# A change to a kernel

A Trainium2 kernel in Tile for eight cores. Each change is traced through the code before it is run; then its result is given, and at the end why.

## The inputs

From the reference program:

~~~python
kernel_name = 'mk_recurrent_d1_jaxref_r4_28ca3b'
~~~

The reference program's inputs, by name, type and shape, before any split over the cores:

~~~text
L0_attn_input_tensor: bfloat16 [2, 4096, 256]
L0_attn_Wx: bfloat16 [512, 256]
L0_attn_Wz: bfloat16 [512, 256]
L0_attn_conv_w: bfloat16 [512, 1, 4]
L0_attn_conv_b: bfloat16 [512]
L0_attn_Wb: bfloat16 [512, 512]
L0_attn_Wc: bfloat16 [512, 512]
L0_attn_Wdt: bfloat16 [8, 512]
L0_attn_b_dt: bfloat16 [8]
L0_attn_log_a: bfloat16 [8]
L0_attn_d_param: bfloat16 [8]
L0_attn_gn_w: bfloat16 [512]
L0_attn_gn_b: bfloat16 [512]
L0_attn_Wout: bfloat16 [256, 512]
L0_ffn_Wr: bfloat16 [256, 8]
L0_ffn_br: bfloat16 [8]
L0_ffn_W_up: bfloat16 [4, 256, 682]
L0_ffn_b_up: bfloat16 [4, 682]
L0_ffn_W_down: bfloat16 [8, 682, 256]
L0_ffn_b_down: bfloat16 [8, 256]
~~~

## The kernel

This version passes the check below.

~~~python
import ml_dtypes
import numpy as np
import concourse.bass as bass
from concourse import mybir
BF = mybir.dt.bfloat16
F32 = mybir.dt.float32
I32 = mybir.dt.int32
ALU = mybir.AluOpType
ACT = mybir.ActivationFunctionType
AX = mybir.AxisListType.X
ET = mybir.EngineType
R = 8
T = 1024
C = 8
D = 256
F = 682
NG = 4
E = 8
CAP = 64
KTOP = 1024
GROUPS = [list(range(8))]
FT = [(i * 128, min(128, F - i * 128)) for i in range(6)]
def input_shard_spec():
    return {}
def _consts():
    k = np.arange(128)
    ident = np.eye(128)
    tri = (k[:, None] <= k[None, :])
    strict = (k[:, None] > k[None, :])
    ones = np.ones((128, 128))
    blk = (k[:, None] // 64 == k[None, :] // 64)
    iota = np.broadcast_to(k[None, :], (128, 128))
    neg = np.where(k[:, None] > k[None, :], -1e30, 0.0)
    return np.concatenate([ident, tri, strict, ones, blk, iota, neg], axis=1).astype(ml_dtypes.bfloat16)
def _flags():
    out = np.zeros((8, 16), np.float32)
    for r in range(8):
        out[r, 0] = float(r % 4 != 0)
        for q in range(8):
            out[r, 1 + q] = float(q // 4 == r // 4)
        for q in range(3):
            out[r, 9 + q] = float(q < r % 4)
    return out
def kernel(tc, ins, outs):
    nc = tc.nc
    ins = {k: a[:] for k, a in ins.items()}
    out = outs[0][:]
    v, s, g, pe = nc.vector, nc.scalar, nc.gpsimd, nc.tensor
    x = ins["L0_attn_input_tensor"].rearrange("b l d -> (b l) d")
    cst_d = nc.inline_tensor(_consts(), name="kconsts")
    flg_d = nc.inline_tensor(_flags(), name="kflags")
    pid = nc.sync.partition_id()
    pidv = nc.vector.partition_id()
    with (
        tc.sbuf_pool(name="w", bufs=1) as W,
        tc.sbuf_pool(name="t2", bufs=2) as P2,
        tc.psum_pool(name="pb", bufs=2) as PB,
        tc.psum_pool(name="pm", bufs=3) as PM,
        tc.psum_pool(name="pq", bufs=1) as PQ,
        tc.manual_schedule(engines={ET.PE, ET.Activation, ET.DVE}),
    ):
        def big(dt=F32):
            return PB.tile([128, 1024], dt, name="big", tag="big")
        def md(shape, dt=F32):
            return PM.tile(shape, dt, name="md", tag="md")
        def bc(ap, shape):
            return ap.to_broadcast(shape)
        xt = W.tile([128, C, D], BF, name="xt")
        xh = W.tile([3, D], BF, name="xh")
        cst = W.tile([128, 7, 128], BF, name="cst")
        flg = W.tile([128, 16], F32, name="flg")
        s.preload_act_table_set("natural_log_exp_and_others")
        for i in range(4):
            nc.sync.dma_start(out=xt[:, 2 * i:2 * i + 2],
                              in_=x[bass.ds(pid * T + 256 * i, 256), :].rearrange("(c p) d -> p c d", p=128))
        nc.scalar.dma_start(out=cst[:], in_=cst_d[:, :].rearrange("p (a b) -> p a b", a=7))
        ident, tri, strict, ones, blk, iota, neg = (cst[:, i, :] for i in range(7))
        def loadw(name, t, p, q):
            w = W.tile([128, t, p], BF, name=name, tag=name)
            q.dma_start(out=w[:], in_=ins["L0_attn_" + name].rearrange("(t p) d -> p t d", p=128))
            return w
        wr = W.tile([128, 2, 8], BF, name="wr")
        nc.scalar.dma_start(out=wr[:], in_=ins["L0_ffn_Wr"].rearrange("(t p) e -> p t e", p=128))
        def brd(key, n):
            t = W.tile([128, n], BF, name="b_" + key)
            nc.sync.dma_start(out=t[:], in_=ins[key].unsqueeze(0).to_broadcast([128, n]))
            return t
        Wx = loadw("Wx", 4, 256, nc.scalar)
        nc.sync.dma_start(out=xh[:], in_=x[bass.ds(((pid + 7) % 8) * T + (T - 3), 3), :])
        nc.sync.dma_start(out=flg[:], in_=flg_d[bass.ds(pid, 1), :].to_broadcast([128, 16]))
        br_b = brd("L0_ffn_br", 8)
        cw = W.tile([128, 4, 4], BF, name="cw")
        nc.sync.dma_start(out=cw[:], in_=ins["L0_attn_conv_w"].rearrange("(t p) o k -> p t (o k)", p=128))
        vec = W.tile([12, 128], BF, name="vec")
        for i, key in enumerate(("conv_b", "gn_w", "gn_b")):
            nc.sync.dma_start(out=vec[4 * i:4 * i + 4, :], in_=ins["L0_attn_" + key].rearrange("(t p) -> t p", p=128))
        Wb = loadw("Wb", 4, 512, nc.sync)
        Wc = loadw("Wc", 4, 512, nc.sync)
        Wdt = W.tile([8, 512], BF, name="Wdt")
        nc.sync.dma_start(out=Wdt[:], in_=ins["L0_attn_Wdt"])
        bdt_b = brd("L0_attn_b_dt", 8)
        la_b = brd("L0_attn_log_a", 8)
        dp_b = brd("L0_attn_d_param", 8)
        Wz = loadw("Wz", 4, 256, nc.sync)
        Wo = W.tile([128, 2, 512], BF, name="Wo")
        nc.sync.dma_start(out=Wo[:], in_=ins["L0_attn_Wout"].rearrange("(t p) d -> p t d", p=128))
        bup = W.tile([4, F], BF, name="bup")
        nc.sync.dma_start(out=bup[:], in_=ins["L0_ffn_b_up"])
        Wu = W.tile([128, NG, 2, F], BF, name="Wu")
        for gi in range(NG):
            nc.sync.dma_start(out=Wu[:, gi], in_=ins["L0_ffn_W_up"][gi].rearrange("(t p) f -> p t f", p=128))
        Wd = W.tile([128, NG, 6, 2, D], BF, name="Wd", tag="Wd")
        for e in range(E):
            src = ins["L0_ffn_W_down"][e]
            nc.sync.dma_start(out=Wd[:, e // 2, 0:5, e % 2, :], in_=src[0:640].rearrange("(t p) d -> p t d", p=128))
            nc.sync.dma_start(out=Wd[0:42, e // 2, 5, e % 2, :], in_=src[640:682])
        nc.sync.dma_start(out=Wd[42:43, :, 5], in_=ins["L0_ffn_b_down"].rearrange("(g a) d -> g a d", a=2).unsqueeze(0))
        eps = W.tile([128, 1], F32, name="eps")
        v.memset(eps[:], 1e-5)
        def rsqrt(dst, var):
            s.activation(out=dst, in_=var, func=ACT.Ln, bias=eps[0:dst.shape[0], :])
            s.activation(out=dst, in_=dst, func=ACT.Exp, scale=-0.5)
        st = W.tile([128, C, 6], F32, name="st")
        mv = W.tile([128, C, 2], F32, name="mv")
        rstd = W.tile([128, C], F32, name="rstd")
        xn = W.tile([128, C, D], BF, name="xn")
        xT = W.tile([128, 2, T], BF, name="xT", tag="xT")
        xnT = W.tile([128, 2, T + 3], BF, name="xnT")
        pk = [big(BF), big(BF)]
        for c in range(C):
            for k in range(2):
                pe.transpose(pk[k][:, c * 128:(c + 1) * 128], xt[:, c, k * 128:(k + 1) * 128], ident)
            v.bn_stats(out=st[:, c], in_=xt[:, c])
            v.bn_aggr(out=mv[:, c], in_=st[:, c])
        for k in range(2):
            s.copy(out=xT[:, k], in_=pk[k][:])
        rsqrt(rstd[:], mv[:, :, 1])
        sth = W.tile([3, 6], F32, name="sth")
        mvh = W.tile([3, 2], F32, name="mvh")
        rsh = W.tile([3, 1], F32, name="rsh")
        xnh = W.tile([3, D], BF, name="xnh")
        v.bn_stats(out=sth[:], in_=xh[:])
        v.bn_aggr(out=mvh[:], in_=sth[:])
        rsqrt(rsh[:], mvh[:, 1:2])
        pr = md([128, C, 8])
        for c in range(C):
            for k in range(2):
                pe.matmul(pr[:, c], lhsT=xT[:, k, c * 128:(c + 1) * 128], rhs=wr[:, k], start=k == 0, stop=k == 1)
        pcs = md([128, 8])
        for k in range(2):
            pe.matmul(pcs[:], lhsT=ones, rhs=wr[:, k], start=k == 0, stop=k == 1)
        csum = W.tile([128, 8], F32, name="csum")
        v.tensor_copy(out=csum[:], in_=pcs[:])
        lg = W.tile([128, C, 8], F32, name="lg")
        lt = W.tile([128, C, 8], F32, name="lt")
        v.tensor_tensor(out=lt[:], in0=bc(mv[:, :, 0:1], [128, C, 8]), in1=bc(csum[:].unsqueeze(1), [128, C, 8]), op=ALU.mult)
        v.tensor_tensor(out=lg[:], in0=pr[:], in1=lt[:], op=ALU.subtract)
        v.tensor_tensor(out=lg[:], in0=lg[:], in1=bc(rstd[:].unsqueeze(2), [128, C, 8]), op=ALU.mult)
        v.tensor_tensor(out=lg[:], in0=lg[:], in1=bc(br_b[:].unsqueeze(1), [128, C, 8]), op=ALU.add)
        mx = W.tile([128, C], F32, name="mx")
        v.tensor_reduce(out=mx[:], in_=lg[:], axis=AX, op=ALU.max)
        v.tensor_tensor(out=lg[:], in0=lg[:], in1=bc(mx[:].unsqueeze(2), [128, C, 8]), op=ALU.subtract)
        s.activation(out=lg[:], in_=lg[:], func=ACT.Exp)
        sx = W.tile([128, C], F32, name="sx")
        for c in range(C):
            v.tensor_scalar(out=xn[:, c], in0=xt[:, c], scalar1=mv[:, c, 0:1], scalar2=rstd[:, c:c + 1],
                            op0=ALU.subtract, op1=ALU.mult)
        v.tensor_reduce(out=sx[:], in_=lg[:], axis=AX, op=ALU.add)
        v.reciprocal(out=sx[:], in_=sx[:])
        sc = W.tile([128, E, C], F32, name="sc")
        v.tensor_tensor(out=sc[:], in0=lg[:].rearrange("p c e -> p e c"),
                        in1=bc(sx[:].unsqueeze(1), [128, E, C]), op=ALU.mult)
        rs = W.tile([128, R, C], F32, name="rs")
        with tc.collective(replica_groups=GROUPS, shared_outs=[rs[:]], sems=1, stream="a") as cc:
            n = cc.remote_dma_broadcast_einops(rs[:], sc[:], remote_sem=cc.sems[0], rearrange="R p S f -> S p R f")
            cc.wait_inc(cc.sems[0], n, acquire=[rs[:]])
        v.tensor_scalar(out=rsh[:], in0=rsh[:], scalar1=flg[0:3, 0:1], scalar2=None, op0=ALU.mult)
        v.tensor_scalar(out=xnh[:], in0=xh[:], scalar1=mvh[:, 0:1], scalar2=rsh[:], op0=ALU.subtract, op1=ALU.mult)
        def copy(eng, dst, src):
            (s.copy if eng is s else eng.tensor_copy)(out=dst, in_=src)
        def transw(name, w, nt, kt, eng):
            o = W.tile([128, kt, nt * 128], BF, name=name + "T", tag={"Wo": "diag", "Wc": "xT"}.get(name, name + "T"))
            per = 1024 // (nt * 128)
            for k0 in range(0, kt, per):
                p = big(BF)
                for kk in range(per):
                    for t in range(nt):
                        pe.transpose(p[:, (kk * nt + t) * 128:(kk * nt + t + 1) * 128],
                                     w[:, t, (k0 + kk) * 128:(k0 + kk + 1) * 128], ident)
                copy(eng, o[:, k0:k0 + per].rearrange("p a b -> p (a b)"), p[:])
            return o
        WxT = transw("Wx", Wx, 4, 2, s)
        vecT = W.tile([128, 12], F32, name="vecT")
        p = md([128, 12], BF)
        pe.transpose(p[:], vec[:], ident[0:12, 0:12])
        s.copy(out=vecT[:], in_=p[:])
        cwf = W.tile([128, 16], F32, name="cwf")
        s.copy(out=cwf[:], in_=cw[:].rearrange("p t k -> p (t k)"))
        diag = W.tile([128, 16, 128], BF, name="diag")
        for i in range(16):
            g.tensor_scalar(out=diag[:, i], in0=ident, scalar1=cwf[:, i:i + 1], scalar2=None, op0=ALU.mult)
        for k in range(2):
            p = big(BF)
            for c in range(C):
                pe.transpose(p[:, c * 128:(c + 1) * 128], xn[:, c, k * 128:(k + 1) * 128], ident)
            v.tensor_copy(out=xnT[:, k, 3:3 + T], in_=p[:])
        p = md([128, 2, 4], BF)
        for k in range(2):
            pe.transpose(p[:, k, 0:3], xnh[:, k * 128:(k + 1) * 128], ident[0:3, 0:3])
        v.tensor_copy(out=xnT[:, :, 0:3], in_=p[:, :, 0:3])
        onesf = W.tile([128, 128], F32, name="onesf")
        v.memset(onesf[:], 1.0)
        cand = W.tile([128, 1], I32, name="cand")
        v.memset(cand[:], 1 << 29)
        junk = W.tile([128, R * C], BF, name="junk")
        rsf = rs[:].rearrange("p r c -> p (r c)")
        srch = {"b": 30, "cand": cand, "cnt": None}
        def compare():
            cnt = P2.tile([128, 1], F32, name="cnt")
            v.tensor_scalar(out=junk[:], in0=rsf, scalar1=srch["cand"][:].bitcast(F32), scalar2=0.0, op0=ALU.is_ge,
                            op1=ALU.add, accum_out=cnt[:])
            srch["cnt"] = cnt
        def tick():
            if srch["b"] < 0:
                return
            if srch["b"] == 30:
                compare()
                srch["b"] = 29
                return
            b = srch["b"]
            pc = PQ.tile([128, 1], F32, name="pc")
            pe.matmul(pc[:], lhsT=onesf[:], rhs=srch["cnt"][:], start=True, stop=True)
            m = P2.tile([128, 1], I32, name="m")
            v.tensor_scalar(out=m[:], in0=pc[:], scalar1=float(KTOP), scalar2=float(1 << b), op0=ALU.is_lt, op1=ALU.mult)
            nb = (1 << (b - 1)) if b else 0
            c2 = W.tile([128, 1], I32, name="cand%d" % b)
            v.scalar_tensor_tensor(out=c2[:], in0=m[:], scalar=nb, in1=srch["cand"][:], op0=ALU.bitwise_or, op1=ALU.bitwise_xor)
            srch["cand"] = c2
            srch["b"] = b - 1
            if b:
                compare()
        xp = W.tile([128, 4, T + 3], BF, name="xp", tag="xp")
        ph = md([128, 4, 4])
        for t in range(4):
            for k in range(2):
                pe.matmul(ph[:, t, 0:3], lhsT=WxT[:, k, t * 128:(t + 1) * 128], rhs=xnT[:, k, 0:3], start=k == 0, stop=k == 1)
        v.tensor_copy(out=xp[:, :, 0:3], in_=ph[:, :, 0:3])
        for t in range(4):
            p = big()
            for k in range(2):
                for n in range(2):
                    pe.matmul(p[:, n * 512:(n + 1) * 512], lhsT=WxT[:, k, t * 128:(t + 1) * 128],
                              rhs=xnT[:, k, 3 + n * 512:3 + (n + 1) * 512], start=k == 0, stop=k == 1)
            copy(v if t % 2 == 0 else s, xp[:, t, 3:], p[:])
        WbT = transw("Wb", Wb, 4, 4, s)
        xc = W.tile([128, 4, T], BF, name="xc")
        for t in range(4):
            p = big()
            for k in range(4):
                for n in range(2):
                    pe.matmul(p[:, n * 512:(n + 1) * 512], lhsT=diag[:, t * 4 + k],
                              rhs=xp[:, t, n * 512 + k:n * 512 + k + 512], start=k == 0, stop=k == 3)
            s.activation(out=xc[:, t], in_=p[:], func=ACT.Silu, bias=vecT[:, t:t + 1])
            tick()
        WdtT = W.tile([128, 4, 8], BF, name="WdtT")
        p = md([128, 4, 8], BF)
        for k in range(4):
            pe.transpose(p[:, k], Wdt[:, k * 128:(k + 1) * 128], ident[0:8, 0:8])
        v.tensor_copy(out=WdtT[:], in_=p[:])
        WcT = transw("Wc", Wc, 4, 4, v)
        tick()
        s.preload_act_table_set("natural_log_exp_and_others")
        pd = md([128, C, 8])
        for c in range(C):
            for k in range(4):
                pe.matmul(pd[:, c], lhsT=xc[:, k, c * 128:(c + 1) * 128], rhs=WdtT[:, k], start=k == 0, stop=k == 3)
        dr = W.tile([128, C, 8], F32, name="dr")
        v.tensor_tensor(out=dr[:], in0=pd[:], in1=bc(bdt_b[:].unsqueeze(1), [128, C, 8]), op=ALU.add)
        da = W.tile([128, C, 8], F32, name="da")
        s.activation(out=da[:], in_=dr[:], func=ACT.Abs)
        s.activation(out=da[:], in_=da[:], func=ACT.Exp, scale=-1.0)
        s.activation(out=da[:], in_=da[:], func=ACT.Ln, bias=1.0)
        ea = W.tile([128, 8], F32, name="ea")
        s.activation(out=ea[:], in_=la_b[:], func=ACT.Exp)
        BT = W.tile([128, 4, T], BF, name="BT", tag="BT")
        CT = W.tile([128, 4, T], BF, name="CT", tag="CT")
        def proj(wt, dst, t, eng):
            p = big()
            for k in range(4):
                for n in range(2):
                    pe.matmul(p[:, n * 512:(n + 1) * 512], lhsT=wt[:, k, t * 128:(t + 1) * 128],
                              rhs=xc[:, k, n * 512:(n + 1) * 512], start=k == 0, stop=k == 3)
            copy(eng, dst[:, t], p[:])
        proj(WbT, BT, 0, s)
        tick()
        dt_ = W.tile([128, C, 8], F32, name="dt_")
        v.scalar_tensor_tensor(out=dt_[:].rearrange("p c h -> p (c h)"), in0=dr[:].rearrange("p c h -> p (c h)"), scalar=0.0,
                               in1=da[:].rearrange("p c h -> p (c h)"), op0=ALU.max, op1=ALU.add)
        adt = W.tile([128, C, 8], BF, name="adt")
        v.scalar_tensor_tensor(out=adt[:], in0=dt_[:], scalar=-1.0, in1=bc(ea[:].unsqueeze(1), [128, C, 8]),
                               op0=ALU.mult, op1=ALU.mult)
        prem = md([128, 2, C * 8])
        for i, m_ in enumerate((strict, tri)):
            pe.matmul(prem[:, i], lhsT=m_, rhs=adt[:].rearrange("p c h -> p (c h)"), start=True, stop=True)
        wd = W.tile([128, C, 8], F32, name="wd")
        wdb = W.tile([128, C, 8], F32, name="wdb")
        ebias = W.tile([128, C, 8], F32, name="ebias")
        v.tensor_scalar(out=ebias[:], in0=dt_[:], scalar1=1e-37, scalar2=None, op0=ALU.max)
        s.activation(out=ebias[:], in_=ebias[:], func=ACT.Ln)
        s.activation(out=wd[:].rearrange("p c h -> p (c h)"), in_=prem[:, 0], func=ACT.Exp)
        v.tensor_tensor(out=ebias[:].rearrange("p c h -> p (c h)"), in0=ebias[:].rearrange("p c h -> p (c h)"), in1=prem[:, 1], op=ALU.subtract)
        v.tensor_tensor(out=wdb[:], in0=wd[:], in1=dt_[:], op=ALU.mult)
        proj(WbT, BT, 1, v)
        tick()
        proj(WbT, BT, 2, s)
        tick()
        proj(WbT, BT, 3, v)
        tick()
        proj(WcT, CT, 0, s)
        tick()
        ecum = W.tile([128, 4, T], BF, name="ecum", tag="ecum")
        ctot = W.tile([128, 4, C], F32, name="ctot")
        for t in range(4):
            p = big()
            for c in range(C):
                for o in (0, 64):
                    pe.matmul(p[o:o + 64, c * 128:(c + 1) * 128], lhsT=bc(adt[:, c, 2 * t + o // 64:2 * t + o // 64 + 1], [128, 64]),
                              rhs=tri, start=True, stop=True)
            s.activation(out=ecum[:, t], in_=p[:], func=ACT.Exp)
            v.tensor_copy(out=ctot[:, t], in_=p[:].rearrange("p (c i) -> p c i", c=C)[:, :, 127])
            tick()
            if t < 3:
                proj(WcT, CT, t + 1, (v, s, v)[t])
                tick()
        estart = W.tile([128, 4, C + 1], F32, name="estart")
        v.memset(estart[:, :, 0], 0.0)
        for c in range(C):
            v.tensor_tensor(out=estart[:, :, c + 1], in0=estart[:, :, c], in1=ctot[:, :, c], op=ALU.add)
        s.activation(out=estart[:], in_=estart[:], func=ACT.Exp)
        dch = W.tile([128, 4, C], F32, name="dch")
        s.activation(out=dch[:], in_=ctot[:], func=ACT.Exp)
        Cl = ecum
        for t in range(4):
            v.tensor_tensor(out=Cl[:, t], in0=CT[:, t], in1=ecum[:, t], op=ALU.mult)
        tick()
        dsel = W.tile([128, 4], F32, name="dsel")
        dpv = dp_b[:].rearrange("p (t a) -> p a t", a=2)
        v.tensor_copy(out=dsel[0:64], in_=dpv[0:64, 0])
        v.tensor_copy(out=dsel[64:128], in_=dpv[64:128, 1])
        dgd = W.tile([128, 4, 128], BF, name="dgd")
        for t in range(4):
            v.tensor_scalar(out=dgd[:, t], in0=ident, scalar1=dsel[:, t:t + 1], scalar2=None, op0=ALU.mult)
        tick()
        ysb = W.tile([128, 4, T], BF, name="ysb")
        Cg = W.tile([128, 4, T], BF, name="Cg", tag="xp")
        st_ = {"S": None, "Sb": None}
        ctxs = {}
        ems = {}
        def ssd_st(c):
            cs = slice(c * 128, (c + 1) * 128)
            p = big()
            for h in range(8):
                t, o = h // 2, (h % 2) * 64
                pe.matmul(p[:, o * 8 + t * 128:o * 8 + (t + 1) * 128], lhsT=BT[o:o + 64, t, cs], rhs=CT[o:o + 64, t, cs],
                          start=True, stop=True)
            Em = ems[c]
            v.tensor_tensor(out=Em[:].rearrange("p a b -> p (a b)"), in0=p[:], in1=Em[:].rearrange("p a b -> p (a b)"), op=ALU.mult)
        def ssd_tr(c):
            cs = slice(c * 128, (c + 1) * 128)
            p = md([128, 1024], BF)
            for t in range(4):
                pe.transpose(p[:, t * 128:(t + 1) * 128], xc[:, t, cs], ident)
                pe.transpose(p[:, 512 + t * 128:512 + (t + 1) * 128], BT[:, t, cs], ident)
            Xt = P2.tile([128, 8, 64], BF, name="Xt")
            Bt = P2.tile([128, 8, 64], BF, name="Bt")
            s.copy(out=Xt[:].rearrange("p h q -> p (h q)"), in_=p[:, 0:512])
            v.tensor_tensor(out=Bt[:], in0=p[:, 512:].rearrange("p (h q) -> p h q", h=8),
                            in1=bc(wdb[:, c].unsqueeze(2), [128, 8, 64]), op=ALU.mult)
            ctxs[c] = (Xt, Bt)
        def ssd_front(c):
            cs = slice(c * 128, (c + 1) * 128)
            p = big()
            Em = P2.tile([128, 8, 128], BF, name="Em")
            for o in range(2):
                pe.matmul(p[:, o * 512:(o + 1) * 512], lhsT=ident, rhs=bc(neg.unsqueeze(1), [128, 4, 128]), start=True, stop=False)
                for t in range(4):
                    pe.matmul(p[:, (o * 4 + t) * 128:(o * 4 + t + 1) * 128], lhsT=bc(adt[:, c, 2 * t + o:2 * t + o + 1], [128, 128]), rhs=tri,
                              start=False, stop=t == 3)
            for o in range(2):
                for t in range(4):
                    sl = o * 4 + t
                    s.activation(out=Em[:, sl], in_=p[:, sl * 128:(sl + 1) * 128], func=ACT.Exp, bias=ebias[:, c, 2 * t + o:2 * t + o + 1])
            ems[c] = Em
        def ssd_back(c):
            cs = slice(c * 128, (c + 1) * 128)
            Em, (Xt, Bt) = ems[c], ctxs[c]
            S, Sb = st_["S"], st_["Sb"]
            pt = md([128, 4, 64])
            for h in range(8):
                t, o = h // 2, (h % 2) * 64
                pe.matmul(pt[o:o + 64, t], lhsT=Bt[:, h], rhs=Xt[:, h], start=True, stop=True)
            S2 = P2.tile([128, 4, 64], F32, name="S2")
            if c == 0:
                v.tensor_copy(out=S2[:], in_=pt[:])
            else:
                v.tensor_tensor(out=S2[:], in0=S[:], in1=bc(dch[:, :, c:c + 1], [128, 4, 64]), op=ALU.mult)
                v.tensor_tensor(out=S2[:], in0=S2[:], in1=pt[:], op=ALU.add)
            st_["S"] = S2
            py = md([128, 4, 128])
            for t in range(4):
                pe.matmul(py[:, t], lhsT=dgd[:, t], rhs=xc[:, t, cs], start=t == 0, stop=False)
            if c:
                for h in range(8):
                    t, o = h // 2, (h % 2) * 64
                    pe.matmul(py[o:o + 64, t], lhsT=Sb[o:o + 64, t], rhs=Cl[o:o + 64, t, cs], start=False, stop=False)
            for h in range(8):
                t, o = h // 2, (h % 2) * 64
                pe.matmul(py[o:o + 64, t], lhsT=Xt[:, h], rhs=Em[:, (h % 2) * 4 + t], start=False, stop=h >= 6)
            s.copy(out=ysb[:, :, cs], in_=py[:])
            if c < C - 1:
                Sb = P2.tile([128, 4, 64], BF, name="Sb")
                g.tensor_copy(out=Sb[:], in_=S2[:])
                st_["Sb"] = Sb
            g.tensor_tensor(out=Cg[:, :, cs], in0=Cl[:, :, cs], in1=bc(estart[:, :, c:c + 1], [128, 4, 128]), op=ALU.mult)
        ssd_tr(0)
        ssd_front(0)
        for c in range(C):
            if c + 1 < C:
                ssd_tr(c + 1)
            ssd_st(c)
            tick()
            if c + 1 < C:
                ssd_front(c + 1)
            ssd_back(c)
            tick()
        while srch["b"] >= 0:
            tick()
        thr = W.tile([128, R, 1], F32, name="thr")
        thm = W.tile([128, 1], F32, name="thm")
        mine = W.tile([128, 260], F32, name="mine")
        v.tensor_copy(out=mine[:, 0:256].rearrange("p (t n) -> p t n", t=4), in_=st_["S"][:])
        v.tensor_copy(out=mine[:, 256:260], in_=estart[:, :, C])
        v.tensor_copy(out=thm[:], in_=srch["cand"][:].bitcast(F32))
        every = W.tile([128, R, 260], F32, name="every", tag="CT")
        with tc.collective(replica_groups=GROUPS, shared_outs=[every[:], thr[:]], sems=2, stream="a") as cc:
            n1 = cc.remote_dma_broadcast_einops(thr[:], thm[:], remote_sem=cc.sems[1], repeat="R p f -> S p R f")
            n0 = cc.remote_dma_broadcast_einops(every[:], mine[:], remote_sem=cc.sems[0], repeat="R p f -> S p R f")
            cc.wait_inc(cc.sems[1], n1, acquire=[thr[:]])
            cc.wait_inc(cc.sems[0], n0, acquire=[every[:]])
        WzT = transw("Wz", Wz, 4, 2, s)
        WoT = transw("Wo", Wo, 2, 4, v)
        bupT = W.tile([128, 6, NG], F32, name="bupT")
        p = md([128, 6, NG], BF)
        for m_, (f0, fn) in enumerate(FT):
            pe.transpose(p[0:fn, m_], bup[:, f0:f0 + fn], ident[0:4, 0:4])
        v.tensor_copy(out=bupT[:, 0:5], in_=p[:, 0:5])
        v.tensor_copy(out=bupT[0:42, 5], in_=p[0:42, 5])
        sz = W.tile([128, 4, T], BF, name="sz")
        for t in range(4):
            p = big()
            for k in range(2):
                for n_ in range(2):
                    pe.matmul(p[:, n_ * 512:(n_ + 1) * 512], lhsT=WzT[:, k, t * 128:(t + 1) * 128],
                              rhs=xnT[:, k, 3 + n_ * 512:3 + (n_ + 1) * 512], start=k == 0, stop=k == 1)
            s.activation(out=sz[:, t], in_=p[:], func=ACT.Silu)
        msk = W.tile([128, C, E], F32, name="msk")
        gmb = W.tile([128, C, E], BF, name="gmb")
        gm = W.tile([128, C, E], F32, name="gm")
        mb = W.tile([128, C, E], BF, name="mb")
        scv = sc[:].rearrange("p e c -> p c e")
        v.tensor_tensor(out=msk[:], in0=scv, in1=bc(thr[:].rearrange("p r o -> p o r"), [128, C, E]), op=ALU.is_ge)
        v.tensor_copy(out=mb[:], in_=msk[:])
        v.tensor_tensor(out=gm[:], in0=msk[:], in1=scv, op=ALU.mult)
        v.tensor_copy(out=gmb[:], in_=gm[:])
        pp = md([128, C, E])
        pt = md([128, 4, E])
        mbv = mb[:].rearrange("p (b a) e -> p a b e", a=2)
        ppv = pp[:].rearrange("p (b a) e -> p a b e", a=2)
        pe.matmul(pp[:], lhsT=tri, rhs=mb[:], start=True, stop=False)
        pe.matmul(ppv[:, 1], lhsT=ones, rhs=mbv[:, 0], start=False, stop=True)
        pe.matmul(pt[:], lhsT=ones, rhs=mbv[:, 0], start=True, stop=False)
        pe.matmul(pt[:], lhsT=ones, rhs=mbv[:, 1], start=False, stop=True)
        pos = W.tile([128, C, E], F32, name="pos")
        posb = W.tile([128, C, E], BF, name="posb")
        v.tensor_tensor(out=pos[:], in0=pp[:], in1=msk[:], op=ALU.mult)
        v.tensor_scalar(out=posb[:], in0=pos[:], scalar1=-1.0, scalar2=None, op0=ALU.add)
        PP = W.tile([128, C, E, CAP], BF, name="PP", tag="adr")
        PGs = []
        PT = W.tile([128, 4, NG, 256], BF, name="PT", tag="BT")
        xs = W.tile([128, 2, 4, E * CAP], BF, name="xs", tag="xc")
        for c in range(C):
            v.tensor_tensor(out=PP[:, c], in0=bc(iota[:, 0:CAP].unsqueeze(1), [128, E, CAP]),
                            in1=bc(posb[:, c].unsqueeze(2), [128, E, CAP]), op=ALU.is_equal)
            PG = P2.tile([128, E, CAP], BF, name="PG")
            g.tensor_tensor(out=PG[:], in0=PP[:, c], in1=bc(gmb[:, c].unsqueeze(2), [128, E, CAP]), op=ALU.mult)
            PGs.append(PG)
            b = c // 2
            if c % 2:
                p = big()
                for k in range(2):
                    for a in range(2):
                        pe.matmul(p[:, k * 512:(k + 1) * 512], lhsT=xn[:, 2 * b + a, k * 128:(k + 1) * 128],
                                  rhs=PP[:, 2 * b + a].rearrange("p e k -> p (e k)"), start=a == 0, stop=a == 1)
                s.copy(out=xs[:, :, b], in_=p[:].rearrange("p (k n) -> p k n", k=2))
                p = md([128, NG, 256], BF)
                for gi in range(NG):
                    for a in range(2):
                        pe.transpose(p[:, gi, a * 128:(a + 1) * 128], PGs[2 * b + a][:, 2 * gi:2 * gi + 2].rearrange("p e k -> p (e k)"), ident)
                v.tensor_copy(out=PT[:, b], in_=p[:])
        ovf = W.tile([128, 1], F32, name="ovf")
        ovi = W.tile([128, 1], I32, name="ovi")
        v.tensor_reduce(out=ovf[:], in_=pt[:].rearrange("p b e -> p (b e)"), axis=AX, op=ALU.max)
        v.tensor_copy(out=ovi[:], in_=ovf[:])
        base = (pidv // 4) * 4
        S0f = W.tile([128, 4, 64], F32, name="S0f")
        aq = W.tile([128, 2, 4], F32, name="aq")
        own = W.tile([128, 3, 260], F32, name="own")
        for q in range(3):
            v.tensor_scalar(out=own[:, q], in0=every[:, bass.ds(base + q, 1), :].rearrange("p o f -> p (o f)"), scalar1=flg[:, 9 + q:10 + q],
                            scalar2=None, op0=ALU.mult)
        S0v = S0f[:].rearrange("p t n -> p (t n)")
        for q in range(1, 3):
            v.tensor_scalar(out=aq[:, q - 1], in0=own[:, q, 256:260], scalar1=1.0, scalar2=flg[:, 9 + q:10 + q], op0=ALU.add, op1=ALU.subtract)
        for q in range(1, 3):
            v.tensor_tensor(out=S0f[:], in0=(own[:, 0, 0:256].rearrange("p (t n) -> p t n", t=4) if q == 1 else S0f[:]),
                            in1=bc(aq[:, q - 1].unsqueeze(2), [128, 4, 64]), op=ALU.mult)
            v.tensor_tensor(out=S0v, in0=S0v, in1=own[:, q, 0:256], op=ALU.add)
        S0 = W.tile([128, 4, 64], BF, name="S0")
        v.tensor_copy(out=S0[:], in_=S0f[:])
        yb = ysb
        gst = W.tile([128, 8], F32, name="gst")
        sq = W.tile([128, T], BF, name="sq")
        for t in range(4):
            p = big()
            for n in range(2):
                for o in (0, 64):
                    pe.matmul(p[o:o + 64, n * 512:(n + 1) * 512], lhsT=S0[o:o + 64, t],
                              rhs=Cg[o:o + 64, t, n * 512:(n + 1) * 512], start=True, stop=True)
            v.scalar_tensor_tensor(out=yb[:, t], in0=p[:], scalar=1.0, in1=ysb[:, t], op0=ALU.mult, op1=ALU.add,
                                   accum_out=gst[:, t:t + 1])
            s.activation(out=sq[:], in_=yb[:, t], func=ACT.Square, accum_out=gst[:, 4 + t:5 + t])
        gall = W.tile([128, R, 8], F32, name="gall")
        with tc.collective(replica_groups=GROUPS, shared_outs=[gall[:]], sems=1, stream="b") as cc:
            n = cc.remote_dma_broadcast_einops(gall[:], gst[:], remote_sem=cc.sems[0], repeat="R p f -> S p R f")
            cc.wait_inc(cc.sems[0], n, acquire=[gall[:]])
        v.tensor_tensor(out=gall[:], in0=gall[:], in1=bc(flg[:, 1:9].unsqueeze(2), [128, R, 8]), op=ALU.mult)
        gs = W.tile([128, 8], F32, name="gs")
        v.tensor_reduce(out=gs[:], in_=gall[:].rearrange("p r f -> p f r"), axis=AX, op=ALU.add)
        blkf = W.tile([128, 128], F32, name="blkf")
        g.tensor_copy(out=blkf[:], in_=blk)
        pg = md([128, 8])
        pe.matmul(pg[:], lhsT=blkf[:], rhs=gs[:], start=True, stop=True)
        gmean = W.tile([128, 8], F32, name="gmean")
        v.tensor_scalar(out=gmean[:], in0=pg[:], scalar1=1.0 / (4096 * 64), scalar2=None, op0=ALU.mult)
        gv = W.tile([128, 4], F32, name="gv")
        v.tensor_tensor(out=gv[:], in0=gmean[:, 0:4], in1=gmean[:, 0:4], op=ALU.mult)
        v.tensor_tensor(out=gv[:], in0=gmean[:, 4:8], in1=gv[:], op=ALU.subtract)
        v.tensor_scalar(out=gv[:], in0=gv[:], scalar1=0.0, scalar2=None, op0=ALU.max)
        rsqrt(gv[:], gv[:])
        ga = W.tile([128, 4], F32, name="ga")
        gb = W.tile([128, 4], F32, name="gb")
        v.tensor_tensor(out=ga[:], in0=gv[:], in1=vecT[:, 4:8], op=ALU.mult)
        v.tensor_tensor(out=gb[:], in0=ga[:], in1=gmean[:, 0:4], op=ALU.mult)
        v.tensor_tensor(out=gb[:], in0=vecT[:, 8:12], in1=gb[:], op=ALU.subtract)
        og = yb
        for t in range(4):
            v.tensor_scalar(out=og[:, t], in0=yb[:, t], scalar1=ga[:, t:t + 1], scalar2=gb[:, t:t + 1], op0=ALU.mult, op1=ALU.add)
            v.tensor_tensor(out=og[:, t], in0=og[:, t], in1=sz[:, t], op=ALU.mult)
        mid = W.tile([128, 2, 6, 512], BF, name="mid")
        v.memset(mid[32:43, :, 5], 1.0)
        oe = W.tile([128, 4, NG, D], BF, name="oe", tag="adr")
        for gi in range(NG):
            mg = mid[:, gi % 2]
            for m_, (f0, fn) in enumerate(FT):
                p = md([128, 512])
                for k in range(2):
                    pe.matmul(p[0:fn], lhsT=Wu[:, gi, k, f0:f0 + fn], rhs=xs[:, k, :, gi * 128:(gi + 1) * 128], start=k == 0, stop=k == 1)
                s.activation(out=mg[0:fn, m_], in_=p[0:fn], func=ACT.Silu, bias=bupT[0:fn, m_, gi:gi + 1])
            for b2 in range(2):
                p = md([128, 2, D])
                for b1 in range(2):
                    b = 2 * b2 + b1
                    for m_ in range(6):
                        kn = (128, 128, 128, 128, 128, 43)[m_]
                        for j in range(2):
                            pe.matmul(p[64 * j:64 * j + 64, b1], lhsT=mg[0:kn, m_, b * 128 + j * 64:b * 128 + j * 64 + 64],
                                      rhs=Wd[0:kn, gi, m_, j], start=m_ == 0, stop=m_ == 5)
                v.tensor_copy(out=oe[:, 2 * b2:2 * b2 + 2, gi], in_=p[:])
        gf = W.tile([128, C, D], BF, name="gf", tag="Wb")
        for b in range(4):
            p = md([128, 2, D])
            for a in range(2):
                for gi in range(NG):
                    pe.matmul(p[:, a], lhsT=PT[:, b, gi, a * 128:(a + 1) * 128], rhs=oe[:, b, gi], start=gi == 0, stop=gi == NG - 1)
            s.activation(out=gf[:, 2 * b:2 * b + 2], in_=p[:], func=ACT.Silu)
        acc = W.tile([128, C, D], F32, name="acc", tag="ecum")
        cntr = nc.values_load(ovi[0:1, 0:1], engines=(ET.PE, ET.Activation, ET.DVE), min_val=0, max_val=256)
        with tc.If(cntr > CAP):
            for gi in range(NG):
                for hf in range(2):
                    mg = mid[:, hf]
                    for m_, (f0, fn) in enumerate(FT):
                        p = md([128, 512])
                        for k in range(2):
                            pe.matmul(p[0:fn], lhsT=Wu[:, gi, k, f0:f0 + fn],
                                      rhs=xnT[:, k, 3 + hf * 512:3 + (hf + 1) * 512], start=k == 0, stop=k == 1)
                        s.activation(out=mg[0:fn, m_], in_=p[0:fn], func=ACT.Silu, bias=bupT[0:fn, m_, gi:gi + 1])
                    for c1 in range(4):
                        c = hf * 4 + c1
                        p = md([128, 2, D])
                        for m_ in range(6):
                            kn = (128, 128, 128, 128, 128, 43)[m_]
                            pe.matmul(p[:], lhsT=mg[0:kn, m_, c1 * 128:(c1 + 1) * 128], rhs=Wd[0:kn, gi, m_], start=m_ == 0, stop=m_ == 5)
                        for j in range(2):
                            e = 2 * gi + j
                            if e == 0:
                                v.tensor_scalar(out=acc[:, c], in0=p[:, j], scalar1=gm[:, c, e:e + 1], scalar2=None, op0=ALU.mult)
                            else:
                                v.scalar_tensor_tensor(out=acc[:, c], in0=p[:, j], scalar=gm[:, c, e:e + 1], in1=acc[:, c],
                                                       op0=ALU.mult, op1=ALU.add)
            s.activation(out=gf[:], in_=acc[:], func=ACT.Silu)
        res = W.tile([128, C, D], BF, name="res", tag="Wc")
        for c in range(C):
            p = md([128, D])
            for k in range(4):
                pe.matmul(p[:], lhsT=og[:, k, c * 128:(c + 1) * 128], rhs=WoT[:, k], start=k == 0, stop=k == 3)
            tmp = P2.tile([128, D], F32, name="tmp")
            v.tensor_tensor(out=tmp[:], in0=p[:], in1=gf[:, c], op=ALU.mult)
            v.tensor_tensor(out=res[:, c], in0=tmp[:], in1=xt[:, c], op=ALU.add)
        full = W.tile([128, R, C * D], BF, name="full", tag="Wd")
        with tc.collective(replica_groups=GROUPS, shared_outs=[full[:]], sems=1, stream="b") as cc:
            n = cc.remote_dma_broadcast_einops(full[:], res[:].rearrange("p c d -> p (c d)"), remote_sem=cc.sems[0],
                                               repeat="R p f -> S p R f")
            cc.wait_inc(cc.sems[0], n, acquire=[full[:]])
        ov = out.rearrange("b l d -> (b l) d").rearrange("(r c p) d -> r p c d", r=R, p=128)
        for r in range(R):
            nc.sync.dma_start(out=ov[r], in_=full[:, r].rearrange("p (c d) -> p c d", c=C))
~~~

## The check

Each version is built for the chip and then run in the instruction-level simulator with its race detector on. The run must end, and the outputs must be finite and agree with the reference within bounds. A version can fail by a data race, a semaphore race, a deadlock, NaN or inf, wrong values, a read of memory that it has not written, or a refusal by the build. The simulator fills memory that was never written with NaN and refuses most reads of bytes that still belong to an earlier tile. Tile gives a tile its slot at its first write; tiles of one tag take their slots in the order in which the code first writes them, while other ready work may be reordered; a deadlock over slots is found when the kernel is built. The race detector takes semaphore waits and drains, with what follows from them, as order. Queue order serves between TensorE's matmuls and transposes, except in the row-tile case below; on another engine it does not order a compute instruction's write after an earlier compute instruction's read, whatever the distance. It also counts as data races, when nothing orders them, two engines on one PSUM bank and 32-partition quadrant, reads included; two matmuls from different row tiles of one tiling mode into one bank and quadrant; and two Pool instructions in which different Q7 cores both read or both write the same 16 partitions, the cores being counted from each operand's start partition. A wait on an engine's compute instruction covers its earlier compute instructions. Most reads of SBUF or PSUM bytes last written under another tensor's name are refused, padding included.

## Change 1, to the kernel above

~~~diff
--- before.py
+++ after.py
@@ -2,6 +2,7 @@
 import numpy as np
 import concourse.bass as bass
 from concourse import mybir
+from concourse.libnrt import PhysicalAddress, get_dma_mask_from_physical, logical_to_physical_core_id
 BF = mybir.dt.bfloat16
 F32 = mybir.dt.float32
 I32 = mybir.dt.int32
@@ -627,11 +628,27 @@
             tmp = P2.tile([128, D], F32, name="tmp")
             v.tensor_tensor(out=tmp[:], in0=p[:], in1=gf[:, c], op=ALU.mult)
             v.tensor_tensor(out=res[:, c], in0=tmp[:], in1=xt[:, c], op=ALU.add)
-        full = W.tile([128, R, C * D], BF, name="full", tag="Wd")
-        with tc.collective(replica_groups=GROUPS, shared_outs=[full[:]], sems=1, stream="b") as cc:
-            n = cc.remote_dma_broadcast_einops(full[:], res[:].rearrange("p c d -> p (c d)"), remote_sem=cc.sems[0],
-                                               repeat="R p f -> S p R f")
-            cc.wait_inc(cc.sems[0], n, acquire=[full[:]])
-        ov = out.rearrange("b l d -> (b l) d").rearrange("(r c p) d -> r p c d", r=R, p=128)
-        for r in range(R):
-            nc.sync.dma_start(out=ov[r], in_=full[:, r].rearrange("p (c d) -> p c d", c=C))
+        full = nc.dram_tensor("full_rows", [R, 4, 128, 2 * D], BF)
+        ov = out.rearrange("b l d -> (b l) d").rearrange("(r b a p) d -> r b p a d", r=R, b=4, p=128)
+        with tc.collective(replica_groups=GROUPS, shared_outs=[full[:]], sems=4, stream="b") as cc:
+            for arm in tc.SwitchCoreId([ET.Pool], n=512):
+                rank = arm.logical % 8
+                phys0 = logical_to_physical_core_id(arm.logical - rank, arm.node_id_4 & 1, trn_type="TRN2")
+                pa0 = PhysicalAddress.from_phys(phys0)
+                if not rank:
+                    cc.wait_entry_barrier(synchronizes=[full[:]])
+                for b in range(4):
+                    if rank:
+                        cc.remote_dma_fused([bass.RemoteDMATransfer(
+                            dma_engine_mask=get_dma_mask_from_physical(arm.pa.phys, phys0),
+                            srcs=[res[:, 2 * b:2 * b + 2].rearrange("p c d -> p (c d)")],
+                            dsts=[bass.Dst(full[rank, b], rid=pa0.rid, pnc=pa0.pnc, write_sem=cc.sems[b].sem)])])
+                    else:
+                        total = sum(bin(get_dma_mask_from_physical(
+                            logical_to_physical_core_id(arm.logical + r, arm.node_id_4 & 1, trn_type="TRN2"), phys0)).count("1")
+                            for r in range(1, R))
+                        cc.wait_inc(cc.sems[b], total, acquire=[full[:, b]])
+        for b in range(4):
+            nc.sync.dma_start(out=ov[0, b], in_=res[:, 2 * b:2 * b + 2])
+            for r in range(1, R):
+                (nc.scalar if r % 2 else nc.sync).dma_start(out=ov[r, b], in_=full[r, b].rearrange("p (a d) -> p a d", a=2))
~~~

### Trace

1. The diff, hunk by hunk.
 - Import hunk: adds `PhysicalAddress`, `get_dma_mask_from_physical` and `logical_to_physical_core_id`.
 - Removed: the SBUF tile `full` (tag "Wd"), the eight-way broadcast with one semaphore, its `wait_inc`, and eight stores on sync.
 - Added: DRAM tensor `full_rows` of [8, 4, 128, 512] bf16, and a new view `ov` split as r, b, p, a, d.
 - Added: a collective on stream "b" with four semaphores and a per-core switch on Pool. Ranks 1 to 7 send four chunks of `res`; rank 0 waits on four counts.
 - Added tail: stores of `res` to `ov[0, b]` and of `full[r, b]` to `ov[r, b]` for r = 1..7, on sync and scalar.

2. Shapes and rows. Does the chunk view keep row order? The old view was "(r c p) d"; the new one is "(r b a p) d" with b=4, p=128, so a=2 and c = 2b + a. For r=0, b=0 the rows are 0..255, from `res[:, 0:2]`. For r=3, b=2, a=1 the first row is 3·1024 + 5·128 = 3712, which is c=5 of rank 3. For r=7, b=3 the last row is 8191. A chunk of `res` is [128, 2, 256], flattened to [128, 512], which equals `full[rank, b]`. The reading side splits 512 into a=2 and d=256 again. The order agrees.

3. Space. SBUF loses the `full` tile under "Wd". That slot was sized by the larger of `Wd` (4·6·2·256·2 = 24576 bytes per partition) and `full` (8·2048·2 = 32768 bytes), so it shrinks by 8192 bytes. `full_rows` is 8·4·128·512·2 = 4 MiB of HBM. Neither fails for space.

4. Sender side. Which bytes does rank 3 send at b=1? `srcs=[res[:, 2 * b:2 * b + 2]...]` is `res[:, 2:4]`, last written by `v.tensor_tensor(out=res[:, c], ...)` at c=2 and c=3. Tile tracks the read of the tile against those writes and puts the wait on Pool. `res` (tag "Wc") is written under its own name before the send. The local stores also only read `res`, so reading beside the remote send is no conflict.

5. Receiver side. Can two senders hit the same bytes? The destination is `full[rank, b]`, distinct for each rank and chunk, and rank 0 sends nothing. Earlier code never touches `full_rows`, so an early arrival cannot overwrite a pending read. The counts are separate, one semaphore per chunk: `write_sem=cc.sems[b].sem`. Rank 0 adds the popcounts of the masks over r = 1..7. Each sender uses `get_dma_mask_from_physical(arm.pa.phys, phys0)`, and rank 0 recomputes it from `logical_to_physical_core_id(arm.logical + r, ...)`, the same pair of arguments. The total therefore counts one increment per participating engine per sender. The Trainium skill says a DMA's engines finish independently and each posts a strongly ordered +1 after its own data. The exact increment of this fused call is not printed; on the printed lines the total matches that scheme.

6. Entry barrier. `if not rank: cc.wait_entry_barrier(...)` runs only on rank 0. Does any sender lack readiness? The senders have only `remote_dma_fused`, whose internal wait is not printed. Rank 0 sends nothing, so an explicit wait there fits a call that otherwise waits on the first send. No printed line shows a semaphore race, and none is claimed.

7. Stores on rank 0. `ov[3, 1]` reads `full[3, 1]` on scalar. Its bytes come from rank 3, and `cc.wait_inc(cc.sems[1], total, acquire=[full[:, 1]])` marks them as written by the Pool wait, so the DMA is held behind it. For r=6, b=3 the store is on sync, behind `cc.sems[3]`. `full[0]` is never written and never read, because the inner loop starts at 1. `ov[0, b]` comes from rank 0's own `res`, which holds rows 0 to 1023. Rank 0's output is complete.

8. Stores on the other ranks. The two final loops stand outside `tc.SwitchCoreId`, so all eight cores run them. On rank 3, who writes `full[1, 0]`? Every `bass.Dst` carries `rid=pa0.rid, pnc=pa0.pnc`, the address of rank 0. No send names rank 3, and rank 3's arm contains no `wait_inc`. The removed block had filled `full` on all eight cores through `remote_dma_broadcast_einops`. After the change, the DRAM tensor of ranks 1 to 7 receives no bytes.

9. Following those reads. On rank 3, `(nc.scalar if r % 2 else nc.sync).dma_start(out=ov[r, b], in_=full[r, b]...)` executes 28 times, for r = 1..7 and b = 0..3, and each time reads local HBM that nothing wrote. The simulator fills such memory with NaN, so the sources for rows 1024 to 8191 of that core's output are never-written bytes. Could a copy of rank 0's tensor be meant? `full[r, b]` has no remote address, so the load is local.

10. Rows 0 to 1023 on the same cores. `ov[0, b]` takes the local `res`, which on rank 3 belongs at rows 3072 to 4095. Those values would be finite and in the wrong place. Only an evaluation of core 0's output alone leaves both points unseen; the printed kernel does not say which cores are compared.

11. Weighing. Shapes, semaphore totals, chunk addresses and rank 0's path hold. The certain fault on every schedule is the read of unwritten `full_rows` on seven cores, met when the tail stores run; misplaced block 0 follows from the same lines. The forecast is a read of never-written memory, with real doubt, because rank 0's output alone would come out right.

Verdict before the run: it reads memory that it has not written, or goes out of bounds (chance of passing: 44 in 100).

### Result

The version produced NaN or inf.

~~~text
concourse.bass_interp.WorkerFailure: Worker process crashed during simulation: 2 (exit code 1), 4 (exit code 1), 6 (exit code 1)
Worker 2 raised bass_rust.NonfiniteError: full_rows has 65536 nan elements, 100%
(The other workers' errors are in this exception's `raised`, and on stderr.)
~~~

## Trying a fix

Steps 8 and 9 found this fault: the message's 65536 nan elements on worker 2 are one chunk `full[r, b]`, 128·512, wholly unwritten. The gather addresses rank 0 alone, so a repair can keep all tail stores, misplaced `ov[0, b]` included, to rank 0.

~~~diff
--- before.py
+++ after.py
@@ -649,6 +649,7 @@
                             for r in range(1, R))
                         cc.wait_inc(cc.sems[b], total, acquire=[full[:, b]])
-        for b in range(4):
-            nc.sync.dma_start(out=ov[0, b], in_=res[:, 2 * b:2 * b + 2])
-            for r in range(1, R):
-                (nc.scalar if r % 2 else nc.sync).dma_start(out=ov[r, b], in_=full[r, b].rearrange("p (a d) -> p a d", a=2))
+        with tc.If(pid < 1):
+            for b in range(4):
+                nc.sync.dma_start(out=ov[0, b], in_=res[:, 2 * b:2 * b + 2])
+                for r in range(1, R):
+                    nc.sync.dma_start(out=ov[r, b], in_=full[r, b].rearrange("p (a d) -> p a d", a=2))
~~~

With the stores under `tc.If(pid < 1)`, ranks 1 to 7 no longer read `full_rows`, and rank 0 still waits for each chunk's count. All 32 stores move to sync, whose register holds `pid`. The main risk is that the other cores' outputs stay unwritten and may be compared too; a lesser one is the condition itself or a hidden count error. Core 0's output alone being judged seems somewhat more likely. Chance of passing: 62 in 100.

The patched version passed the check.

The run confirms that with the tail stores confined to rank 0 the check passes, although ranks 1 to 7 then write no output; it was not run on a chip. The patch cures the fault and gives up the split of the stores over two queues. "All 32 stores move to sync" is false: 16 were on sync already, and only the 16 with odd `r` moved from scalar.

## Why change 1 failed

The deciding rule is that a core's bf16 DRAM tensor made by `nc.dram_tensor`, which neither that core nor a remote send has written, reads as NaN in the simulator; it comes from the check's text and the message. A store of `full` placed after the switch runs on all eight cores, and on a rank without arrivals its wait for the count is met without any data: `cc.wait_inc` executes nothing by itself, and the join pads the counts of arms that announce less. Before the change, the broadcast filled `full` on every core.

On a chip, only the checker objects, since the affected stores write outputs that the patched version never produces.

The trace in hindsight. The trace reached the real cause; steps 8 and 9 decided it. Step 7 is false in "marks them as written by the Pool wait": `cc.wait_inc` executes nothing, and the stores wait for the count themselves through `acquire=`. Steps 5 and 6 rest partly on unprinted parts, the increment of the fused send and its internal readiness wait; the patched version leaves both as they were and passes. The doubt in step 10 over which cores are compared is settled as far as the check goes: the patched version writes no output on ranks 1 to 7, and this is accepted. Step 10 is false in holding that an evaluation of core 0's output alone would leave the unwritten read unseen, and step 11 rests its doubt on that: the error on worker 2 names `full_rows`, the source of the read, so it does not depend on which outputs are compared. The second fault of step 10, the misplaced block 0 on those ranks, is absent under `tc.If(pid < 1)`.

To carry over. When an all-to-all broadcast is replaced by sends to one core, check that every later read of the receiving buffer is also confined to that core, since code after the per-core switch runs on all of them.
